# Prologue rebalancing: first x split moved to VectorE, constant loads moved to the SP queue, first mixing-bias rows from one matmul, and low-part weight splits shared out again

A Trainium2 kernel in raw Bass, reviewed for correctness before it was run.

## The reference

~~~python
import numpy as np
import jax
import jax.numpy as jnp
def _softmax(x, axis=-1):
    return jax.nn.softmax(x, axis=axis)
def _gelu(x):
    return jax.nn.gelu(x, approximate=True)
def _silu(x):
    return jax.nn.silu(x)
def _sigmoid(x):
    return jax.nn.sigmoid(x)
def _layernorm(x, axis=-1, eps=1e-05):
    m = jnp.mean(x, axis=axis, keepdims=True)
    v = jnp.var(x, axis=axis, keepdims=True)
    return (x - m) / jnp.sqrt(v + eps)
def _scatter_add(tgt, idx, src, axis=0):
    return tgt.at[idx].add(src)
def _segment_sum(src, seg, n):
    return jax.ops.segment_sum(src, seg, n)
kernel_name = 'mk_adaln_ffn_d1_seqx_r4_e15d12'
def setup_inputs(seed: int=0):
    np.random.seed(seed)
    _w = jnp.asarray
    def _rec_inputs():
        import jax
        import jax.numpy as jnp
        _rk = jax.random.key(seed)
        x = -0.000125 + 0.9999 * jax.random.normal(jax.random.fold_in(_rk, 1), (64, 64, 1024), jnp.float32)
        _lenS = 64 - jax.random.randint(jax.random.fold_in(_rk, 7), (64,), 0, max(1, 64 // 4) + 1, jnp.int32)
        _lenS2 = 64 - jax.random.randint(jax.random.fold_in(_rk, 8), (64,), 0, max(1, 64 // 4) + 1, jnp.int32)
        cond_128 = 0.0061147 + 1.02565 * jax.random.normal(jax.random.fold_in(_rk, 11), (64, 128), jnp.float32)
        return (x, cond_128)
    x, cond_128 = _rec_inputs()
    def _L0_cond_setup():
        import jax, jax.numpy as jnp
        import numpy as np
        K = 8
        T = 1.0
        D_EMBD = 128
        IN_C = 64
        OUT_C = 64
        BS = 32
        H = 1024
        HID = 128
        key = jax.random.key(seed)
        ks = jax.random.split(key, 10)
        s = lambda fan_in: 1.0 / np.sqrt(fan_in)
        return {'x': jax.random.normal(ks[0], (BS, IN_C, H), dtype=jnp.float32), 'embedding': jax.random.normal(ks[1], (BS, D_EMBD), dtype=jnp.float32), 'W0': jax.random.normal(ks[2], (D_EMBD, HID), dtype=jnp.float32) * s(D_EMBD), 'b0': jnp.zeros((HID,), dtype=jnp.float32), 'W1': jax.random.normal(ks[3], (HID, HID), dtype=jnp.float32) * s(HID), 'b1': jnp.zeros((HID,), dtype=jnp.float32), 'W2': jax.random.normal(ks[4], (HID, K), dtype=jnp.float32) * s(HID), 'b2': jnp.zeros((K,), dtype=jnp.float32), 'weight': jax.random.normal(ks[5], (K, OUT_C, IN_C, 1), dtype=jnp.float32) * s(IN_C), 'bias_k': jax.random.normal(ks[6], (K, OUT_C), dtype=jnp.float32) * 0.1}
    _L0_cond_all = _L0_cond_setup()
    _L0_cond_in = {k: v for k, v in _L0_cond_all.items() if k in ('W0', 'b0', 'W1', 'b1', 'W2', 'b2', 'weight', 'bias_k')}
    del _L0_cond_all
    def _L0_ffn_setup():
        import jax, jax.numpy as jnp
        import numpy as np
        RANKS = (8, 16, 32, 64)
        TOPK = 1
        SCALING = 1.0 / 4
        key = jax.random.key(seed)
        ks = jax.random.split(key, 7)
        D_IN, D_OUT, MAX_R, N_RANKS = (1024, 1024, 64, len(RANKS))
        B_, S_ = (4, 512)
        return {'hidden_states': jax.random.normal(ks[0], (B_, S_, D_IN), jnp.float32), 'W': jax.random.normal(ks[1], (D_OUT, D_IN), jnp.float32) * 0.02, 'b': jax.random.normal(ks[2], (D_OUT,), jnp.float32) * 0.02, 'A': jax.random.normal(ks[3], (MAX_R, D_IN), jnp.float32) * 0.02, 'B': jnp.zeros((D_OUT, MAX_R), jnp.float32) + jax.random.normal(ks[4], (D_OUT, MAX_R), jnp.float32) * 0.02, 'gate_w': jax.random.normal(ks[5], (N_RANKS, D_IN), jnp.float32) * 0.02, 'gate_b': jax.random.normal(ks[6], (N_RANKS,), jnp.float32) * 0.02}
    _L0_ffn_all = _L0_ffn_setup()
    _L0_ffn_in = {k: v for k, v in _L0_ffn_all.items() if k in ('W', 'b', 'A', 'B', 'gate_w', 'gate_b')}
    del _L0_ffn_all
    return {'x': x, 'cond_128': cond_128, 'L0_cond_W0': _L0_cond_in['W0'], 'L0_cond_b0': _L0_cond_in['b0'], 'L0_cond_W1': _L0_cond_in['W1'], 'L0_cond_b1': _L0_cond_in['b1'], 'L0_cond_W2': _L0_cond_in['W2'], 'L0_cond_b2': _L0_cond_in['b2'], 'L0_cond_weight': _L0_cond_in['weight'], 'L0_cond_bias_k': _L0_cond_in['bias_k'], 'L0_ffn_W': _L0_ffn_in['W'], 'L0_ffn_b': _L0_ffn_in['b'], 'L0_ffn_A': _L0_ffn_in['A'], 'L0_ffn_B': _L0_ffn_in['B'], 'L0_ffn_gate_w': _L0_ffn_in['gate_w'], 'L0_ffn_gate_b': _L0_ffn_in['gate_b']}
def reference(x, cond_128, L0_cond_W0, L0_cond_b0, L0_cond_W1, L0_cond_b1, L0_cond_W2, L0_cond_b2, L0_cond_weight, L0_cond_bias_k, L0_ffn_W, L0_ffn_b, L0_ffn_A, L0_ffn_B, L0_ffn_gate_w, L0_ffn_gate_b):
    import jax
    import jax.numpy as jnp
    def _L0_cond_ref(x, embedding, W0, b0, W1, b1, W2, b2, weight, bias_k):
        import jax, jax.numpy as jnp
        import numpy as np
        K = 8
        T = 1.0
        D_EMBD = 128
        IN_C = 64
        OUT_C = 64
        BS = 32
        H = 1024
        HID = 128
        h = jax.nn.gelu(embedding @ W0 + b0, approximate=False)
        h = jax.nn.gelu(h @ W1 + b1, approximate=False)
        att = jax.nn.softmax((h @ W2 + b2) / T, axis=-1)
        agg_w = jnp.einsum('bk,koi->boi', att, weight[..., 0])
        agg_b = att @ bias_k
        out = jnp.einsum('boi,bih->boh', agg_w, x) + agg_b[:, :, None]
        return out
    def _L0_ffn_ref(hidden_states, W, b, A, B, gate_w, gate_b):
        import jax, jax.numpy as jnp
        import numpy as np
        RANKS = (8, 16, 32, 64)
        TOPK = 1
        SCALING = 1.0 / 4
        bsz, seq, d_in = hidden_states.shape
        out = jnp.einsum('bsd,od->bso', hidden_states, W) + b
        x = hidden_states.reshape(-1, d_in)
        scores = x @ gate_w.T + gate_b
        probs = jax.nn.softmax(scores, axis=-1)
        routing_weights, selected = jax.lax.top_k(probs, TOPK)
        routing_weights = routing_weights / jnp.sum(routing_weights, axis=-1, keepdims=True)
        lora_outputs = jnp.stack([x @ A[:r, :].T @ B[:, :r].T for r in RANKS], axis=1)
        sel = jnp.take_along_axis(lora_outputs, selected[:, :, None], axis=1)
        final = jnp.sum(sel * routing_weights[:, :, None], axis=1)
        return out + final.reshape(bsz, seq, -1)
    x = x + _L0_ffn_ref(_L0_cond_ref(x, cond_128, L0_cond_W0, L0_cond_b0, L0_cond_W1, L0_cond_b1, L0_cond_W2, L0_cond_b2, L0_cond_weight, L0_cond_bias_k), L0_ffn_W, L0_ffn_b, L0_ffn_A, L0_ffn_B, L0_ffn_gate_w, L0_ffn_gate_b)
    return x
_drawn_inputs = setup_inputs
def setup_inputs(seed=0):
    import zlib
    import numpy as np
    out = dict(_drawn_inputs(seed))
    spreads = {'L0_cond_b0': (0.0, 0.8), 'L0_cond_b1': (0.0, 0.483), 'L0_cond_b2': (0.0, 0.445)}
    factors = {'L0_ffn_b': 2.883, 'L0_ffn_gate_w': 3.42, 'L0_ffn_gate_b': 8.0}
    for name, (base, spread) in spreads.items():
        noise = np.random.default_rng([zlib.crc32(name.encode()), seed]).standard_normal(out[name].shape)
        drawn = base * np.exp(spread * noise) if base else spread * noise
        out[name] = jnp.asarray(drawn.astype(out[name].dtype))
    for name, factor in factors.items():
        out[name] = (out[name] * factor).astype(out[name].dtype)
    return out
~~~

## The kernel before

This version passed the check below.

~~~python
from contextlib import ExitStack
import concourse.bass as bass
from concourse import mybir
F32 = mybir.dt.float32
F32R = mybir.dt.float32r
ALU = mybir.AluOpType
ACT = mybir.ActivationFunctionType
AX_X = mybir.AxisListType.X
P = 128
BANK = 512
RANKS = (8, 16, 32, 64)
def adaln_ffn(nc, x, layer0, layer12, b2, kernels, bias_k, wag, b, bt, gate_b, out):
    NB, C, H = x.shape
    O = b.shape[0]
    R = bt.shape[0]
    E = gate_b.shape[0]
    K = bias_k.shape[0]
    HID = layer0.shape[0]
    T = NB * C // P
    KC = H // P
    PAIRS = KC // 2
    RE = R + E
    NCOL = O + RE
    BANKS = 3
    CB = NCOL // BANKS
    UNROLL = 4
    ROW_BH, ROW_BL = 64, 96
    LAST_BANKS = (2, 0, 1)
    K_TRANSPOSE, K_LORA = 2, 4
    W_POOL = (1, 3, 5, 7)
    assert P == 2 * C and HID == P and NB == C and KC == 8
    assert layer0.shape[1] == NB + HID + 1 and layer12.shape[1] == HID + K + 1 and wag.shape[1] == NCOL
    assert NCOL % (2 * BANKS) == 0 and CB <= BANK and O > (BANKS - 1) * CB
    assert len(RANKS) == E and RANKS[-1] == R == C and T % UNROLL == 0 and T * K <= BANK
    x_t = x.rearrange("(t b) c h -> t (b c) h", b=2)
    out_t = out.rearrange("(t b) c h -> t (b c) h", b=2)
    with ExitStack() as ctx:
        def sb(name, shape, dt=F32):
            return ctx.enter_context(nc.sbuf_tensor(name, shape, dt))
        def sem(name):
            return ctx.enter_context(nc.semaphore(name))
        xin = sb("xin", [P, UNROLL, H])
        wraw = sb("wraw", [P, KC, NCOL])
        ysum = wraw[:, 0:2, 0:H]
        xh = sb("xh", [P, 2, H], F32R)
        xl = sb("xl", [P, 2, H], F32R)
        bias_lo = sb("bias_lo", [P, 2, 2, P])
        hb = sb("hb", [P, 2, 2 * P])
        hh = sb("hh", [P, 2, KC, P], F32R)
        hl = sb("hl", [P, 2, KC, P], F32R)
        wth = sb("wth", [P, KC, NCOL], F32R)
        wtl = sb("wtl", [P, KC, NCOL], F32R)
        bt_h = sb("bt_h", [P, O], F32R)
        bt_l = sb("bt_l", [P, O], F32R)
        aggb = sb("aggb", [P, T, P])
        ident = sb("ident", [P, P])
        kern = sb("kern", [P, C, K])
        attp = sb("attp", [P, T, K])
        prod = sb("prod", [P, C, K])
        aggw = sb("aggw", [P, C])
        bd = sb("bd", [P, 2, 2 * P], F32R)
        gbias = sb("gbias", [P, RE])
        u = sb("u", [P, RE])
        pmax = sb("pmax", [P, E])
        um = sb("um", [P, R])
        usplit = sb("usplit", [P, 2 * R])
        ut_hl = sb("ut_hl", [P, P], F32R)
        ut_h1 = sb("ut_h1", [P, P], F32R)
        cw0 = sb("cw0", [P, NB + HID + 1])
        condt, w0, b0_col = cw0[:, 0:NB], cw0[:, NB:NB + HID], cw0[:, NB + HID:]
        cw12 = sb("cw12", [P, HID + K + 1])
        w1, w2, b1_col = cw12[:, 0:HID], cw12[:, HID:HID + K], cw12[:, HID + K:]
        b2r = sb("b2r", [NB, K])
        bk = sb("bk", [K, C])
        h1t = sb("h1t", [P, NB])
        h2t = sb("h2t", [P, NB])
        logit = sb("logit", [NB, K])
        expo = sb("expo", [NB, K])
        att = sb("att", [NB, K])
        sm = sb("sm", [NB, 4])
        warm = sb("warm", [1, 2])
        attt = sb("attt", [K, NB])
        aggbn = sb("aggbn", [NB, C])
        own = sb("own", [NB, 2, T])
        attd = sb("attd", [NB, 2 * T, K])
        ones = sb("ones", [NB, C])
        own0 = sb("own0", [NB, 2, C])
        bt_raw = sb("bt_raw", [P, O])
        brow = sb("brow", [P, O])
        agg_scratch = nc.dram_tensor("agg_scratch", [NB, C], F32, kind="Internal").ap()
        p_out = ctx.enter_context(nc.psum_tensor("p_out", [P, 2, BANKS, BANK], F32))
        p_mix = ctx.enter_context(nc.psum_tensor("p_mix", [P, 2, BANK], F32))
        ps_h1 = p_out[:, 1, 0, 0:NB]
        ps_h2 = p_out[:, 1, 1, 0:NB]
        ps_logit = p_out[0:NB, 1, 0, P:P + K]
        ps_attp0 = p_out[:, 1, 1, P:P + K]
        ps_attt = p_out[0:K, 1, 2, 0:NB]
        ps_aggb0 = p_out[:, 1, 0, 2 * P:2 * P + 4 * C]
        ps_attp = p_out[:, 1, 1, 2 * P:2 * P + T * K]
        ps_aggbn = p_out[0:NB, 1, 2, P:P + C]
        s_ident = sem("s_ident")
        s_clear = sem("s_clear")
        s_cond0_in = sem("s_cond0_in")
        s_cond1_in = sem("s_cond1_in")
        s_cond2_in = sem("s_cond2_in")
        s_kern_in = sem("s_kern_in")
        s_bk_in = sem("s_bk_in")
        s_w_in = [sem(f"s_w_in{i}") for i in range(KC)]
        s_lora_in = sem("s_lora_in")
        s_gate_in = sem("s_gate_in")
        s_x_in = [sem(f"s_x_in{i}") for i in range(UNROLL)]
        s_stored = [sem(f"s_stored{i}") for i in range(2)]
        s_aggb_out = sem("s_aggb_out")
        s_aggb_in = sem("s_aggb_in")
        s_aggb0 = sem("s_aggb0")
        s_xl0 = sem("s_xl0")
        s_cond_mm = sem("s_cond_mm")
        s_gelu = sem("s_gelu")
        s_sm = sem("s_sm")
        s_exp = sem("s_exp")
        s_att = sem("s_att")
        s_attt = sem("s_attt")
        s_attd = sem("s_attd")
        s_aggbn = sem("s_aggbn")
        s_attp = sem("s_attp")
        s_wt_hi = sem("s_wt_hi")
        s_wt_lo = sem("s_wt_lo")
        s_wt_pool = sem("s_wt_pool")
        s_bt_hi = sem("s_bt_hi")
        s_bt_lo = sem("s_bt_lo")
        s_prod = sem("s_prod")
        s_aggw = sem("s_aggw")
        s_xh = sem("s_xh")
        s_bdh = sem("s_bdh")
        s_xl = sem("s_xl")
        s_mix = sem("s_mix")
        s_bias = sem("s_bias")
        s_hb = sem("s_hb")
        s_hh = sem("s_hh")
        s_hl = sem("s_hl")
        s_main = sem("s_main")
        s_chain = sem("s_chain")
        s_um = sem("s_um")
        s_ut = sem("s_ut")
        s_utc = sem("s_utc")
        s_lora = sem("s_lora")
        s_y = sem("s_y")
        CHAIN = 4
        block = ctx.enter_context(nc.Block())
        def follows(i, j, n):
            return not isinstance(i, int) or i * UNROLL + j >= n
        def run(engine, step, first):
            for t in range(1, first):
                step(0, t)
            loops = (T - 2 - first) // UNROLL
            with engine.Fori(0, loops) as i:
                for j in range(first, first + UNROLL):
                    step(i, j)
            for t in range(first + loops * UNROLL, T - 1):
                step(t // UNROLL, t % UNROLL)
        def splits(i, j):
            return not isinstance(i, int) or i * UNROLL + j + 2 < T
        def bank_columns(n):
            return slice(n * CB, min((n + 1) * CB, O))
        @block.sync
        def _(sp):
            sp.dma_start(cw0[:, :], layer0).then_inc(s_cond0_in, 16)
            sp.dma_start(xin[:, 0, :], x_t[0]).then_inc(s_x_in[0], 16)
            for k in range(KC):
                sp.dma_start(wraw[:, k, :], wag[k * P:(k + 1) * P, :]).then_inc(s_w_in[k], 16)
                if k == 3:
                    sp.dma_start(xin[:, 1, :], x_t[1]).then_inc(s_x_in[1], 16)
            sp.wait_ge(s_aggbn, 1)
            sp.dma_start(agg_scratch, aggbn[:, :]).then_inc(s_aggb_out, 16)
            sp.wait_ge(s_clear, 4)
            sp.dma_start(xin[:, 2, :], x_t[2]).then_inc(s_x_in[2], 16)
            for h in (slice(0, R), slice(R, P)):
                sp.dma_start(bt_raw[h, :], bt).then_inc(s_lora_in, 16)
            for r in (ROW_BH, ROW_BL):
                sp.dma_start(brow[r:r + 1, :], b.rearrange("(a o) -> a o", a=1)).then_inc(s_lora_in, 16)
            sp.dma_start(gbias[:, R:RE], gate_b.partition_broadcast(P)).then_inc(s_gate_in, 16)
            sp.wait_ge(s_aggb_out, 16)
            sp.dma_start(aggb[:, 2:, :].rearrange("p t n -> p (t n)"),
                         agg_scratch[4:, :].rearrange("b c -> (b c)").partition_broadcast(P)).then_inc(s_aggb_in, 16)
            sp.dma_start(xin[:, 3, :], x_t[3]).then_inc(s_x_in[3], 16)
            def store(i, j):
                sp.wait_ge(s_y, i * UNROLL + (j + 1))
                sp.dma_start(out_t[i * UNROLL + j], ysum[:, j % 2, :]).then_inc(s_stored[j % 2], 16)
            with sp.Fori(0, T // UNROLL - 1) as i:
                for j in range(UNROLL):
                    store(i, j)
                    sp.dma_start(xin[:, j, :], x_t[i * UNROLL + (j + UNROLL)]).then_inc(s_x_in[j], 16)
            for j in range(UNROLL - 1):
                store(T // UNROLL - 1, j)
            for m, n in enumerate(LAST_BANKS):
                cols = bank_columns(n)
                sp.wait_ge(s_y, T + m)
                sp.dma_start(out_t[T - 1][:, cols], ysum[:, (T - 1) % 2, cols]).then_inc(s_stored[(T - 1) % 2], 16)
            sp.wait_ge(s_stored[0], 16 * T // 2)
            sp.wait_ge(s_stored[1], 16 * (T // 2 + BANKS - 1))
        @block.gpsimd
        def _(pool):
            nc.gpsimd.memset(ident[:, :], 0.0).then_inc(s_ident, 1)
            nc.gpsimd.memset(own[:, :, :], 0.0).then_inc(s_ident, 1)
            nc.gpsimd.memset(own0[:, :, :], 0.0).then_inc(s_ident, 1)
            pool.wait_ge(s_ident, 3)
            nc.gpsimd.affine_select(out=ident[:, :], in_=ident[:, :], compare_op=ALU.not_equal, fill=1.0, base=0,
                                    pattern=[[-1, P]], channel_multiplier=1).then_inc(s_ident, 1)
            nc.gpsimd.affine_select(out=own[:, :, :], in_=own[:, :, :], compare_op=ALU.not_equal, fill=1.0, base=0,
                                    pattern=[[-1, 2], [-2, T]], channel_multiplier=1).then_inc(s_ident, 1)
            nc.gpsimd.affine_select(out=own0[:, :, :], in_=own0[:, :, :], compare_op=ALU.not_equal, fill=1.0, base=0,
                                    pattern=[[-1, 2], [0, C]], channel_multiplier=1).then_inc(s_ident, 1)
            nc.gpsimd.memset(gbias[:, :], 0.0).then_inc(s_clear, 1)
            nc.gpsimd.memset(brow[:, :], 0.0).then_inc(s_clear, 1)
            nc.gpsimd.memset(bd[:, :, :].bitcast(F32), 0.0).then_inc(s_clear, 1)
            nc.gpsimd.memset(ut_h1[:, :].bitcast(F32), 1.0).then_inc(s_clear, 1)
            def x_lo(t):
                pool.wait_ge(s_xh, t + 1)
                nc.gpsimd.tensor_tensor(xl[:, t % 2, :], xin[:, t, :], xh[:, t % 2, :].bitcast(F32),
                                        ALU.subtract).then_inc(s_xl0, 1)
            def w_lo(k):
                pool.wait_ge(s_wt_hi, k + 1)
                nc.gpsimd.tensor_tensor(wtl[:, k, :], wraw[:, k, :], wth[:, k, :].bitcast(F32),
                                        ALU.subtract).then_inc(s_wt_pool, 1)
            pool.wait_ge(s_x_in[0], 16)
            nc.gpsimd.tensor_copy(xh[:, 0, :], xin[:, 0, :]).then_inc(s_xh, 1)
            x_lo(0)
            pool.wait_ge(s_att, 1)
            nc.gpsimd.tensor_tensor(attd[:, :, :],
                                    own[:, :, :].rearrange("p d t -> p (d t)").unsqueeze(2).broadcast_to([NB, 2 * T, K]),
                                    att[:, :].unsqueeze(1).broadcast_to([NB, 2 * T, K]), ALU.mult).then_inc(s_attd, 1)
            w_lo(W_POOL[0])
            w_lo(W_POOL[1])
            x_lo(1)
            w_lo(W_POOL[2])
            w_lo(W_POOL[3])
            x_lo(2)
        @block.scalar
        def _(act):
            act.wait_ge(s_sm, 1)
            nc.scalar.activation(warm[:, 1:2], warm[:, 0:1], ACT.Gelu)
            act.dma_start(cw12[:, :], layer12).then_inc(s_cond1_in, 16)
            act.dma_start(b2r[:, :], b2.partition_broadcast(NB)).then_inc(s_cond2_in, 16)
            for h in (slice(0, C), slice(C, P)):
                act.dma_start(kern[h, :, :], kernels).then_inc(s_kern_in, 16)
            act.dma_start(bk[:, :], bias_k).then_inc(s_bk_in, 16)
            def w_hi(k):
                act.wait_ge(s_w_in[k], 16)
                nc.scalar.activation(wth[:, k, :], wraw[:, k, :], ACT.Copy).then_inc(s_wt_hi, 1)
            def x_hi(i, j):
                act.wait_ge(s_x_in[j % UNROLL], i * 16 + 16 * (j // UNROLL + 1))
                if follows(i, j, 2):
                    act.wait_ge(s_mix, i * PAIRS * UNROLL + PAIRS * (j - 1))
                nc.scalar.activation(xh[:, j % 2, :], xin[:, j % UNROLL, :], ACT.Copy).then_inc(s_xh, 1)
            def bd_hi(i, j):
                act.wait_ge(s_aggw, i * UNROLL + (j + 1))
                nc.scalar.activation(bd[0:C, j % 2, 0:C], aggw[0:C, :], ACT.Copy)
                nc.scalar.activation(bd[C:P, j % 2, C:P], aggw[C:P, :], ACT.Copy).then_inc(s_bdh, 1)
            def hidden_hi(i, j, g):
                act.wait_ge(s_hb, i * PAIRS * UNROLL + (PAIRS * j + g + 1))
                if g == 0 and follows(i, j, 2):
                    act.wait_ge(s_main, i * UNROLL + (j - 1))
                dst = hh[:, j % 2, 2 * g:2 * g + 2, :].rearrange("p k n -> p (k n)")
                nc.scalar.activation(dst, hb[:, g % 2, :], ACT.Copy).then_inc(s_hh, 1)
            def u_transposed(i, j):
                act.wait_ge(s_ut, i * UNROLL + (j + 1))
                if follows(i, j, 1):
                    act.wait_ge(s_lora, i * UNROLL + j)
                src = p_mix[:, 0, 0:P]
                nc.scalar.activation(ut_hl[:, :], src, ACT.Copy)
                nc.scalar.activation(ut_h1[0:R, :], src[0:R, :], ACT.Copy).then_inc(s_utc, 1)
            act.wait_ge(s_cond0_in, 16)
            act.wait_ge(s_cond_mm, 1)
            nc.scalar.activation(h1t[:, :], ps_h1, ACT.Gelu, bias=b0_col).then_inc(s_gelu, 1)
            act.wait_ge(s_cond1_in, 16)
            act.wait_ge(s_cond_mm, 2)
            nc.scalar.activation(h2t[:, :], ps_h2, ACT.Gelu, bias=b1_col).then_inc(s_gelu, 1)
            nc.scalar.activation(warm[:, 1:2], warm[:, 0:1], ACT.Exp)
            act.wait_ge(s_sm, 4)
            nc.scalar.activation(expo[:, :], logit[:, :], ACT.Exp, bias=sm[:, 1:2],
                                 accum_out=sm[:, 2:3]).then_inc(s_exp, 1)
            w_hi(0)
            w_hi(1)
            act.wait_ge(s_clear, 4)
            bd_hi(0, 0)
            w_hi(2)
            hidden_hi(0, 0, 0)
            hidden_hi(0, 0, 1)
            w_hi(3)
            hidden_hi(0, 0, 2)
            hidden_hi(0, 0, 3)
            act.wait_ge(s_xh, 1)
            x_hi(0, 1)
            w_hi(4)
            bd_hi(0, 1)
            for k in range(5, KC):
                w_hi(k)
            x_hi(0, 2)
            for g in range(PAIRS):
                hidden_hi(0, 1, g)
                if g == 1:
                    bd_hi(0, 2)
            act.wait_ge(s_lora_in, 16 * 4)
            nc.scalar.activation(bt_h[:, :], bt_raw[:, :], ACT.Copy).then_inc(s_bt_hi, 1)
            nc.scalar.activation(bt_l[R:P, :], brow[R:P, :], ACT.Copy).then_inc(s_bt_hi, 1)
            def step(i, j):
                hidden_hi(i, j + 1, 0)
                u_transposed(i, j - 1)
                if splits(i, j):
                    x_hi(i, j + 2)
                    bd_hi(i, j + 2)
                for g in range(1, PAIRS):
                    hidden_hi(i, j + 1, g)
            run(act, step, 2)
            u_transposed(0, T - 2)
            u_transposed(0, T - 1)
        @block.vector
        def _(dve):
            def w_lo(k):
                dve.wait_ge(s_wt_hi, k + 1)
                nc.vector.tensor_tensor(wtl[:, k, :], wraw[:, k, :], wth[:, k, :].bitcast(F32),
                                        ALU.subtract).then_inc(s_wt_lo, 1)
            def mixing_weights(i, j, weights=None):
                t = i * UNROLL + j
                weights = attp[:, t, :] if weights is None else weights
                nc.vector.tensor_tensor(prod[:, :, :], kern[:, :, :], weights.unsqueeze(1).broadcast_to([P, C, K]),
                                        ALU.mult).then_inc(s_prod, 1)
                dve.wait_ge(s_prod, t + 1)
                nc.vector.reduce_sum(aggw[:, :], prod[:, :, :], AX_X).then_inc(s_aggw, 1)
            def bd_lo(i, j):
                dve.wait_ge(s_bdh, i * UNROLL + (j + 1))
                for h in (slice(0, C), slice(C, P)):
                    last = nc.vector.tensor_tensor(bd[h, j % 2, P + h.start:P + h.stop], aggw[h, :],
                                                   bd[h, j % 2, h].bitcast(F32), ALU.subtract)
                last.then_inc(s_xl, 1)
            def x_lo(i, j):
                dve.wait_ge(s_xh, i * UNROLL + (j + 1))
                nc.vector.tensor_tensor(xl[:, j % 2, :], xin[:, j % UNROLL, :], xh[:, j % 2, :].bitcast(F32),
                                        ALU.subtract)
            def hidden(i, j, g):
                done = i * PAIRS * UNROLL + (PAIRS * j + g + 1)
                dve.wait_ge(s_mix, done)
                bias = aggb[:, i * UNROLL + j, :].unsqueeze(1).broadcast_to([P, 2, P])
                pair = p_mix[:, g % 2, :].rearrange("p (k a n) -> p a k n", k=2, a=2)
                nc.vector.tensor_tensor(bias_lo[:, g % 2, :, :], pair[:, 1], bias, ALU.add).then_inc(s_bias, 1)
                dve.wait_ge(s_bias, done)
                nc.vector.tensor_tensor(hb[:, g % 2, :].rearrange("p (k n) -> p k n", k=2), pair[:, 0],
                                        bias_lo[:, g % 2, :, :], ALU.add).then_inc(s_hb, 1)
            def hidden_lo(i, j, g):
                dve.wait_ge(s_hh, i * PAIRS * UNROLL + (PAIRS * j + g + 1))
                hs = hh[:, j % 2, 2 * g:2 * g + 2, :].rearrange("p k n -> p (k n)")
                ls = hl[:, j % 2, 2 * g:2 * g + 2, :].rearrange("p k n -> p (k n)")
                nc.vector.tensor_tensor(ls, hb[:, g % 2, :], hs.bitcast(F32), ALU.subtract).then_inc(s_hl, 1)
            def residual(i, j):
                dve.wait_ge(s_lora, i * UNROLL + (j + 1))
                if follows(i, j, 2):
                    dve.wait_ge(s_stored[j % 2], i * 16 * (UNROLL // 2) + 16 * (j // 2))
                full = (BANKS - 1) * CB
                nc.vector.tensor_tensor(ysum[:, j % 2, 0:full].rearrange("p (a n) -> p a n", n=CB),
                                        p_out[:, j % 2, 0:BANKS - 1, 0:CB],
                                        xin[:, j % UNROLL, 0:full].rearrange("p (a n) -> p a n", n=CB), ALU.add)
                nc.vector.tensor_tensor(ysum[:, j % 2, full:O], p_out[:, j % 2, BANKS - 1, 0:O - full],
                                        xin[:, j % UNROLL, full:O], ALU.add).then_inc(s_y, 1)
            def last_residual():
                q, slot = (T - 1) % 2, (T - 1) % UNROLL
                dve.wait_ge(s_stored[q], 16 * (T // 2 - 1))
                for m, n in enumerate(LAST_BANKS):
                    cols = bank_columns(n)
                    dve.wait_ge(s_lora, T + m)
                    nc.vector.tensor_tensor(ysum[:, q, cols], p_out[:, q, n, 0:cols.stop - cols.start],
                                            xin[:, slot, cols], ALU.add).then_inc(s_y, 1)
            def route(i, j):
                done = i * CHAIN * UNROLL + CHAIN * j
                dve.wait_ge(s_main, i * UNROLL + (j + 1))
                nc.vector.tensor_tensor(u[:, :], p_out[:, j % 2, BANKS - 1, CB - RE:CB], gbias[:, :],
                                        ALU.add).then_inc(s_chain, 1)
                dve.wait_ge(s_chain, done + 1)
                for e in range(1, E):
                    last = nc.vector.reduce_max(pmax[:, e:e + 1], u[:, R:R + e + 1], AX_X)
                last.then_inc(s_chain, 1)
                dve.wait_ge(s_chain, done + 2)
                nc.vector.tensor_copy(um[:, 0:RANKS[0]], u[:, 0:RANKS[0]])
                for e in range(1, E):
                    cols = slice(RANKS[e - 1], RANKS[e])
                    before = u[:, R:R + 1] if e == 1 else pmax[:, e - 1:e]
                    last = nc.vector.scalar_tensor_tensor(
                        out=um[:, cols], in0=before.broadcast_to([P, RANKS[e] - RANKS[e - 1]]),
                        scalar=pmax[:, E - 1:E], in1=u[:, cols], op0=ALU.is_lt, op1=ALU.mult)
                last.then_inc(s_chain, 1)
                dve.wait_ge(s_chain, done + 3)
                if follows(i, j, 1):
                    dve.wait_ge(s_ut, i * UNROLL + j)
                nc.vector.tensor_copy(usplit[:, 0:R].bitcast(F32R), um[:, :]).then_inc(s_chain, 1)
                dve.wait_ge(s_chain, done + 4)
                nc.vector.tensor_tensor(usplit[:, R:2 * R], um[:, :], usplit[:, 0:R], ALU.subtract).then_inc(s_um, 1)
            nc.vector.memset(warm[:, :], 0.0).then_inc(s_sm, 1)
            nc.vector.memset(ones[:, :], 1.0)
            dve.wait_ge(s_cond2_in, 16)
            dve.wait_ge(s_cond_mm, 3)
            nc.vector.tensor_tensor(logit[:, :], ps_logit, b2r[:, :], ALU.add).then_inc(s_sm, 1)
            dve.wait_ge(s_sm, 2)
            nc.vector.reduce_max(sm[:, 0:1], logit[:, :], AX_X).then_inc(s_sm, 1)
            dve.wait_ge(s_sm, 3)
            nc.vector.tensor_scalar_mul(sm[:, 1:2], sm[:, 0:1], -1.0).then_inc(s_sm, 1)
            dve.wait_ge(s_exp, 1)
            nc.vector.reciprocal(sm[:, 3:4], sm[:, 2:3]).then_inc(s_sm, 1)
            dve.wait_ge(s_sm, 5)
            nc.vector.tensor_scalar(att[:, :], expo[:, :], sm[:, 3:4], None, ALU.mult).then_inc(s_att, 1)
            dve.wait_ge(s_kern_in, 16 * 2)
            dve.wait_ge(s_cond_mm, 4)
            mixing_weights(0, 0, ps_attp0)
            dve.wait_ge(s_cond_mm, 5)
            nc.vector.tensor_copy(attt[:, :], ps_attt).then_inc(s_attt, 1)
            bd_lo(0, 0)
            dve.wait_ge(s_cond_mm, 6)
            nc.vector.tensor_copy(aggb[:, 0:2, :].rearrange("p t n -> p (t n)"), ps_aggb0).then_inc(s_aggb0, 1)
            dve.wait_ge(s_aggb0, 1)
            hidden(0, 0, 0)
            hidden(0, 0, 1)
            hidden_lo(0, 0, 0)
            w_lo(0)
            hidden_lo(0, 0, 1)
            hidden(0, 0, 2)
            hidden(0, 0, 3)
            w_lo(2)
            hidden_lo(0, 0, 2)
            hidden_lo(0, 0, 3)
            dve.wait_ge(s_cond_mm, 7)
            nc.vector.tensor_copy(aggbn[:, :], ps_aggbn).then_inc(s_aggbn, 1)
            dve.wait_ge(s_cond_mm, 8)
            nc.vector.tensor_copy(attp[:, :, :].rearrange("p t k -> p (t k)"), ps_attp).then_inc(s_attp, 1)
            dve.wait_ge(s_attp, 1)
            mixing_weights(0, 1)
            w_lo(4)
            bd_lo(0, 1)
            w_lo(6)
            hidden(0, 1, 0)
            hidden(0, 1, 1)
            hidden_lo(0, 1, 0)
            mixing_weights(0, 2)
            hidden_lo(0, 1, 1)
            hidden(0, 1, 2)
            hidden(0, 1, 3)
            bd_lo(0, 2)
            hidden_lo(0, 1, 2)
            hidden_lo(0, 1, 3)
            dve.wait_ge(s_bt_hi, 1)
            nc.vector.tensor_tensor(bt_l[0:R, :], bt_raw[0:R, :], bt_h[0:R, :].bitcast(F32),
                                    ALU.subtract).then_inc(s_bt_lo, 1)
            dve.wait_ge(s_bt_hi, 2)
            nc.vector.tensor_tensor(bt_l[ROW_BL:ROW_BL + 1, :], brow[ROW_BL:ROW_BL + 1, :],
                                    bt_l[ROW_BL:ROW_BL + 1, :].bitcast(F32), ALU.subtract).then_inc(s_bt_lo, 1)
            dve.wait_ge(s_gate_in, 16)
            dve.wait_ge(s_aggb_in, 16)
            def step(i, j):
                route(i, j - 1)
                hidden(i, j + 1, 0)
                if splits(i, j):
                    mixing_weights(i, j + 2)
                hidden_lo(i, j + 1, 0)
                hidden(i, j + 1, 1)
                if splits(i, j):
                    x_lo(i, j + 2)
                    bd_lo(i, j + 2)
                hidden_lo(i, j + 1, 1)
                hidden(i, j + 1, 2)
                residual(i, j - 1)
                hidden_lo(i, j + 1, 2)
                hidden(i, j + 1, 3)
                hidden_lo(i, j + 1, 3)
            run(dve, step, 3)
            route(0, T - 2)
            residual(0, T - 2)
            route(0, T - 1)
            last_residual()
        @block.tensor
        def _(pe):
            def mix(i, j, k):
                g, q = k // 2, j % 2
                if k == 0:
                    pe.wait_ge(s_xl, i * UNROLL + (j + 1))
                if k == 0 and not follows(i, j, 3):
                    pe.wait_ge(s_xl0, j + 1)
                if k % 2 == 0 and (g >= 2 or follows(i, j, 1)):
                    pe.wait_ge(s_hb, i * PAIRS * UNROLL + (PAIRS * j + g - 1))
                if k == 4 and follows(i, j, 2):
                    pe.wait_ge(s_utc, i * UNROLL + (j - 1))
                cols = slice(k * P, (k + 1) * P)
                at = k % 2 * 2 * P
                nc.tensor.matmul(p_mix[:, g % 2, at:at + 2 * P], xh[:, q, cols], bd[:, q, :], start=True, stop=False)
                last = nc.tensor.matmul(p_mix[:, g % 2, at:at + P], xl[:, q, cols], bd[:, q, 0:P],
                                        start=False, stop=True)
                if k % 2 == 1:
                    last.then_inc(s_mix, 1)
            def main(i, j, k, bank_range=range(BANKS)):
                q = j % 2
                for m, (h, w) in enumerate(((hh, wth), (hh, wtl), (hl, wth))):
                    for n in bank_range:
                        last = nc.tensor.matmul(p_out[:, q, n, 0:CB], h[:, q, k, :], w[:, k, n * CB:(n + 1) * CB],
                                                start=k == 0 and m == 0, stop=k == KC - 1 and m == 2)
                if k == KC - 1 and BANKS - 1 in bank_range:
                    last.then_inc(s_main, 1)
            def transpose_u(i, j):
                pe.wait_ge(s_um, i * UNROLL + (j + 1))
                nc.tensor.transpose(p_mix[:, 0, 0:P], usplit[:, :], ident[:, :]).then_inc(s_ut, 1)
            def lora(i, j, bank_range=range(BANKS)):
                pe.wait_ge(s_utc, i * UNROLL + (j + 1))
                for n in bank_range:
                    cols = bank_columns(n)
                    o = p_out[:, j % 2, n, 0:cols.stop - cols.start]
                    nc.tensor.matmul(o, ut_hl[:, :], bt_h[:, cols], start=False, stop=False, skip_group_check=True)
                    last = nc.tensor.matmul(o, ut_h1[:, :], bt_l[:, cols], start=False, stop=True,
                                            skip_group_check=True)
                last.then_inc(s_lora, 1)
            pe.wait_ge(s_cond0_in, 16)
            nc.tensor.matmul(ps_h1, w0, condt, start=True, stop=True).then_inc(s_cond_mm, 1)
            pe.wait_ge(s_gelu, 1)
            pe.wait_ge(s_cond1_in, 16)
            nc.tensor.matmul(ps_h2, w1, h1t[:, :], start=True, stop=True).then_inc(s_cond_mm, 1)
            pe.wait_ge(s_gelu, 2)
            nc.tensor.matmul(ps_logit, h2t[:, :], w2, start=True, stop=True).then_inc(s_cond_mm, 1)
            pe.wait_ge(s_ident, 6)
            pe.wait_ge(s_att, 1)
            nc.tensor.matmul(ps_attp0, own0[:, :, :].rearrange("b d c -> b (d c)"), att[:, :],
                             start=True, stop=True).then_inc(s_cond_mm, 1)
            nc.tensor.transpose(ps_attt, att[:, :], ident[0:NB, 0:NB]).then_inc(s_cond_mm, 1)
            pe.wait_ge(s_attt, 1)
            pe.wait_ge(s_bk_in, 16)
            for m in range(4):
                last = nc.tensor.matmul(ps_aggb0[:, m * C:(m + 1) * C], attt[:, m:m + 1].broadcast_to([K, P]),
                                        bk[:, :], start=True, stop=True)
            last.then_inc(s_cond_mm, 1)
            nc.tensor.matmul(ps_aggbn, attt[:, :], bk[:, :], start=True, stop=True).then_inc(s_cond_mm, 1)
            pe.wait_ge(s_attd, 1)
            for d in range(2):
                last = nc.tensor.matmul(ps_attp[d * C:(d + 1) * C, :], ones[:, :],
                                        attd[:, d * T:(d + 1) * T, :].rearrange("b t k -> b (t k)"),
                                        start=True, stop=True)
            last.then_inc(s_cond_mm, 1)
            for k in range(KC // 2):
                mix(0, 0, k)
            for k in range(KC):
                if k < 2:
                    mix(0, 0, KC // 2 + 2 * k)
                    mix(0, 0, KC // 2 + 2 * k + 1)
                if k >= KC // 2:
                    mix(0, 1, 2 * k - KC)
                    mix(0, 1, 2 * k - KC + 1)
                if k % 2 == 0:
                    pe.wait_ge(s_hl, k // 2 + 1)
                pe.wait_ge(s_wt_hi, k + 1)
                if k in W_POOL:
                    pe.wait_ge(s_wt_pool, W_POOL.index(k) + 1)
                else:
                    pe.wait_ge(s_wt_lo, k + 1 - sum(c < k for c in W_POOL))
                main(0, 0, k)
            pe.wait_ge(s_aggbn, 1)
            pe.wait_ge(s_attp, 1)
            def step(i, j):
                for k in range(KC):
                    mix(i, j + 1, k)
                    if k % 2 == 0:
                        pe.wait_ge(s_hl, i * PAIRS * UNROLL + (PAIRS * j + k // 2 + 1))
                    if k == 0 and follows(i, j, 2):
                        pe.wait_ge(s_y, i * UNROLL + (j - 1))
                    main(i, j, k)
                    if k == K_TRANSPOSE:
                        pe.wait_ge(s_hb, i * PAIRS * UNROLL + (PAIRS * j + PAIRS + 1))
                        transpose_u(i, j - 1)
                    if k == K_LORA and not follows(i, j, 2):
                        pe.wait_ge(s_bt_lo, 2)
                    if k == K_LORA:
                        lora(i, j - 1)
            run(pe, step, 2)
            pe.wait_ge(s_y, T - 2)
            for m, n in enumerate(LAST_BANKS):
                for k in range(KC):
                    if m == 0 and k % 2 == 0:
                        pe.wait_ge(s_hl, PAIRS * (T - 1) + k // 2 + 1)
                    main(0, T - 1, k, (n,))
                if m == 0:
                    transpose_u(0, T - 2)
                if m == 1:
                    lora(0, T - 2)
            pe.wait_ge(s_utc, T - 1)
            transpose_u(0, T - 1)
            for n in LAST_BANKS:
                lora(0, T - 1, (n,))
def kernel(**inputs):
    import numpy as np
    import concourse.bacc as bacc
    from concourse.bass_utils import run_bass_kernel_spmd
    layer = {name: inputs[f"L0_cond_{name}"] for name in ("W0", "b0", "W1", "b1", "W2", "b2", "weight", "bias_k")}
    ffn = {name: inputs[f"L0_ffn_{name}"] for name in ("W", "b", "A", "B", "gate_w", "gate_b")}
    laid_out = {
        "x": inputs["x"],
        "layer0": np.concatenate([inputs["cond_128"].T, layer["W0"], layer["b0"][:, None]], axis=1),
        "layer12": np.concatenate([layer["W1"], layer["W2"], layer["b1"][:, None]], axis=1),
        "b2": layer["b2"],
        "kernels": np.transpose(layer["weight"][..., 0], (2, 1, 0)),
        "bias_k": layer["bias_k"],
        "wag": np.concatenate([ffn["W"].T, ffn["A"].T, ffn["gate_w"].T], axis=1),
        "b": ffn["b"],
        "bt": ffn["B"].T,
        "gate_b": ffn["gate_b"],
    }
    nc = bacc.Bacc("TRN2", target_bir_lowering=False, num_devices=1)
    arrays, args = {}, []
    for name, a in laid_out.items():
        a = np.ascontiguousarray(a)
        arrays[f"in_{name}"] = a
        args.append(nc.dram_tensor(f"in_{name}", a.shape, mybir.dt.from_np(a.dtype), kind="ExternalInput").ap())
    shape = inputs["x"].shape
    args.append(nc.dram_tensor("out_0", shape, F32, kind="ExternalOutput").ap())
    adaln_ffn(nc, *args)
    result = run_bass_kernel_spmd(nc, [arrays], core_ids=[0])
    return result.results[0]["out_0"]
~~~

## The change

The change shortens the start-up phase before the steady loop. SP now issues the small constant loads. VectorE rounds the first x tile in place of GpSimd, and GpSimd takes the low part of weight chunk 0. The first four bias rows come from one matmul of `ones[0:K, :]` against a VectorE product `attbk`, replacing four broadcast matmuls. The first mixing matmuls are issued before the less urgent `ps_aggbn` and `ps_attp` products, and the ScalarE and VectorE prologues are reordered to match.

~~~diff
--- before.py
+++ after.py
@@ -26,9 +26,9 @@
     UNROLL = 4
     ROW_BH, ROW_BL = 64, 96
     LAST_BANKS = (2, 0, 1)
     K_TRANSPOSE, K_LORA = 2, 4
-    W_POOL = (1, 3, 5, 7)
+    W_POOL = (0, 1, 3, 5, 7)
     assert P == 2 * C and HID == P and NB == C and KC == 8
     assert layer0.shape[1] == NB + HID + 1 and layer12.shape[1] == HID + K + 1 and wag.shape[1] == NCOL
     assert NCOL % (2 * BANKS) == 0 and CB <= BANK and O > (BANKS - 1) * CB
     assert len(RANKS) == E and RANKS[-1] == R == C and T % UNROLL == 0 and T * K <= BANK
@@ -82,9 +82,10 @@
         attt = sb("attt", [K, NB])
         aggbn = sb("aggbn", [NB, C])
         own = sb("own", [NB, 2, T])
         attd = sb("attd", [NB, 2 * T, K])
-        ones = sb("ones", [NB, C])
+        ones = sb("ones", [NB, P])
+        attbk = sb("attbk", [K, 4, C])
         own0 = sb("own0", [NB, 2, C])
         bt_raw = sb("bt_raw", [P, O])
         brow = sb("brow", [P, O])
         agg_scratch = nc.dram_tensor("agg_scratch", [NB, C], F32, kind="Internal").ap()
@@ -120,8 +121,9 @@
         s_exp = sem("s_exp")
         s_att = sem("s_att")
         s_attt = sem("s_attt")
         s_attd = sem("s_attd")
+        s_attbk = sem("s_attbk")
         s_aggbn = sem("s_aggbn")
         s_attp = sem("s_attp")
         s_wt_hi = sem("s_wt_hi")
         s_wt_lo = sem("s_wt_lo")
@@ -165,18 +167,22 @@
         @block.sync
         def _(sp):
             sp.dma_start(cw0[:, :], layer0).then_inc(s_cond0_in, 16)
             sp.dma_start(xin[:, 0, :], x_t[0]).then_inc(s_x_in[0], 16)
+            sp.dma_start(b2r[:, :], b2.partition_broadcast(NB)).then_inc(s_cond2_in, 16)
+            for h in (slice(0, C), slice(C, P)):
+                sp.dma_start(kern[h, :, :], kernels).then_inc(s_kern_in, 16)
+            sp.dma_start(bk[:, :], bias_k).then_inc(s_bk_in, 16)
             for k in range(KC):
                 sp.dma_start(wraw[:, k, :], wag[k * P:(k + 1) * P, :]).then_inc(s_w_in[k], 16)
-                if k == 3:
+                if k == 2:
                     sp.dma_start(xin[:, 1, :], x_t[1]).then_inc(s_x_in[1], 16)
             sp.wait_ge(s_aggbn, 1)
             sp.dma_start(agg_scratch, aggbn[:, :]).then_inc(s_aggb_out, 16)
-            sp.wait_ge(s_clear, 4)
             sp.dma_start(xin[:, 2, :], x_t[2]).then_inc(s_x_in[2], 16)
             for h in (slice(0, R), slice(R, P)):
                 sp.dma_start(bt_raw[h, :], bt).then_inc(s_lora_in, 16)
+            sp.wait_ge(s_clear, 4)
             for r in (ROW_BH, ROW_BL):
                 sp.dma_start(brow[r:r + 1, :], b.rearrange("(a o) -> a o", a=1)).then_inc(s_lora_in, 16)
             sp.dma_start(gbias[:, R:RE], gate_b.partition_broadcast(P)).then_inc(s_gate_in, 16)
             sp.wait_ge(s_aggb_out, 16)
@@ -221,30 +227,24 @@
             def w_lo(k):
                 pool.wait_ge(s_wt_hi, k + 1)
                 nc.gpsimd.tensor_tensor(wtl[:, k, :], wraw[:, k, :], wth[:, k, :].bitcast(F32),
                                         ALU.subtract).then_inc(s_wt_pool, 1)
-            pool.wait_ge(s_x_in[0], 16)
-            nc.gpsimd.tensor_copy(xh[:, 0, :], xin[:, 0, :]).then_inc(s_xh, 1)
             x_lo(0)
             pool.wait_ge(s_att, 1)
             nc.gpsimd.tensor_tensor(attd[:, :, :],
                                     own[:, :, :].rearrange("p d t -> p (d t)").unsqueeze(2).broadcast_to([NB, 2 * T, K]),
                                     att[:, :].unsqueeze(1).broadcast_to([NB, 2 * T, K]), ALU.mult).then_inc(s_attd, 1)
             w_lo(W_POOL[0])
             w_lo(W_POOL[1])
             x_lo(1)
-            w_lo(W_POOL[2])
-            w_lo(W_POOL[3])
+            for k in W_POOL[2:]:
+                w_lo(k)
             x_lo(2)
         @block.scalar
         def _(act):
             act.wait_ge(s_sm, 1)
             nc.scalar.activation(warm[:, 1:2], warm[:, 0:1], ACT.Gelu)
             act.dma_start(cw12[:, :], layer12).then_inc(s_cond1_in, 16)
-            act.dma_start(b2r[:, :], b2.partition_broadcast(NB)).then_inc(s_cond2_in, 16)
-            for h in (slice(0, C), slice(C, P)):
-                act.dma_start(kern[h, :, :], kernels).then_inc(s_kern_in, 16)
-            act.dma_start(bk[:, :], bias_k).then_inc(s_bk_in, 16)
             def w_hi(k):
                 act.wait_ge(s_w_in[k], 16)
                 nc.scalar.activation(wth[:, k, :], wraw[:, k, :], ACT.Copy).then_inc(s_wt_hi, 1)
             def x_hi(i, j):
@@ -285,13 +285,13 @@
             bd_hi(0, 0)
             w_hi(2)
             hidden_hi(0, 0, 0)
             hidden_hi(0, 0, 1)
-            w_hi(3)
+            act.wait_ge(s_xh, 1)
+            x_hi(0, 1)
             hidden_hi(0, 0, 2)
             hidden_hi(0, 0, 3)
-            act.wait_ge(s_xh, 1)
-            x_hi(0, 1)
+            w_hi(3)
             w_hi(4)
             bd_hi(0, 1)
             for k in range(5, KC):
                 w_hi(k)
@@ -394,8 +394,10 @@
                 dve.wait_ge(s_chain, done + 4)
                 nc.vector.tensor_tensor(usplit[:, R:2 * R], um[:, :], usplit[:, 0:R], ALU.subtract).then_inc(s_um, 1)
             nc.vector.memset(warm[:, :], 0.0).then_inc(s_sm, 1)
             nc.vector.memset(ones[:, :], 1.0)
+            dve.wait_ge(s_x_in[0], 16)
+            nc.vector.tensor_copy(xh[:, 0, :], xin[:, 0, :]).then_inc(s_xh, 1)
             dve.wait_ge(s_cond2_in, 16)
             dve.wait_ge(s_cond_mm, 3)
             nc.vector.tensor_tensor(logit[:, :], ps_logit, b2r[:, :], ALU.add).then_inc(s_sm, 1)
             dve.wait_ge(s_sm, 2)
@@ -409,25 +411,27 @@
             dve.wait_ge(s_kern_in, 16 * 2)
             dve.wait_ge(s_cond_mm, 4)
             mixing_weights(0, 0, ps_attp0)
             dve.wait_ge(s_cond_mm, 5)
+            dve.wait_ge(s_bk_in, 16)
+            nc.vector.tensor_tensor(attbk[:, :, :], ps_attt[:, 0:4].unsqueeze(2).broadcast_to([K, 4, C]),
+                                    bk[:, :].unsqueeze(1).broadcast_to([K, 4, C]), ALU.mult).then_inc(s_attbk, 1)
             nc.vector.tensor_copy(attt[:, :], ps_attt).then_inc(s_attt, 1)
             bd_lo(0, 0)
             dve.wait_ge(s_cond_mm, 6)
             nc.vector.tensor_copy(aggb[:, 0:2, :].rearrange("p t n -> p (t n)"), ps_aggb0).then_inc(s_aggb0, 1)
             dve.wait_ge(s_aggb0, 1)
             hidden(0, 0, 0)
             hidden(0, 0, 1)
             hidden_lo(0, 0, 0)
-            w_lo(0)
             hidden_lo(0, 0, 1)
             hidden(0, 0, 2)
             hidden(0, 0, 3)
-            w_lo(2)
+            dve.wait_ge(s_cond_mm, 7)
+            nc.vector.tensor_copy(aggbn[:, :], ps_aggbn).then_inc(s_aggbn, 1)
             hidden_lo(0, 0, 2)
             hidden_lo(0, 0, 3)
-            dve.wait_ge(s_cond_mm, 7)
-            nc.vector.tensor_copy(aggbn[:, :], ps_aggbn).then_inc(s_aggbn, 1)
+            w_lo(2)
             dve.wait_ge(s_cond_mm, 8)
             nc.vector.tensor_copy(attp[:, :, :].rearrange("p t k -> p (t k)"), ps_attp).then_inc(s_attp, 1)
             dve.wait_ge(s_attp, 1)
             mixing_weights(0, 1)
@@ -523,23 +527,21 @@
             pe.wait_ge(s_att, 1)
             nc.tensor.matmul(ps_attp0, own0[:, :, :].rearrange("b d c -> b (d c)"), att[:, :],
                              start=True, stop=True).then_inc(s_cond_mm, 1)
             nc.tensor.transpose(ps_attt, att[:, :], ident[0:NB, 0:NB]).then_inc(s_cond_mm, 1)
+            pe.wait_ge(s_attbk, 1)
+            nc.tensor.matmul(ps_aggb0, ones[0:K, :], attbk[:, :, :].rearrange("k b c -> k (b c)"),
+                             start=True, stop=True).then_inc(s_cond_mm, 1)
+            for k in range(KC // 2):
+                mix(0, 0, k)
             pe.wait_ge(s_attt, 1)
-            pe.wait_ge(s_bk_in, 16)
-            for m in range(4):
-                last = nc.tensor.matmul(ps_aggb0[:, m * C:(m + 1) * C], attt[:, m:m + 1].broadcast_to([K, P]),
-                                        bk[:, :], start=True, stop=True)
-            last.then_inc(s_cond_mm, 1)
             nc.tensor.matmul(ps_aggbn, attt[:, :], bk[:, :], start=True, stop=True).then_inc(s_cond_mm, 1)
             pe.wait_ge(s_attd, 1)
             for d in range(2):
-                last = nc.tensor.matmul(ps_attp[d * C:(d + 1) * C, :], ones[:, :],
+                last = nc.tensor.matmul(ps_attp[d * C:(d + 1) * C, :], ones[:, 0:C],
                                         attd[:, d * T:(d + 1) * T, :].rearrange("b t k -> b (t k)"),
                                         start=True, stop=True)
             last.then_inc(s_cond_mm, 1)
-            for k in range(KC // 2):
-                mix(0, 0, k)
             for k in range(KC):
                 if k < 2:
                     mix(0, 0, KC // 2 + 2 * k)
                     mix(0, 0, KC // 2 + 2 * k + 1)
~~~

## The check

The check is the build for the chip, then a run in the instruction-level simulator with its race detector on. The run must end, and the outputs must be finite and agree with the reference within bounds. The ways it can end:

A. it passes
B. a data race: two accesses to the same memory (SBUF, PSUM or DRAM) that nothing orders, a PSUM bank conflict among them
C. a semaphore race: a wait that different increments can meet, or an increment or clear that is not ordered with a wait and can change what the wait sees
D. deadlock or hang: instructions wait on each other for ever, whether the build finds the cycle, the simulator stops, or the run times out
E. NaN or inf turns up in an output or on the way
F. wrong values: finite, but they differ from the reference by more than the check allows
G. a read of memory that was never written or still holds another tile's data, or an access out of bounds
H. the build refuses the kernel: no space, an operand or instruction that the hardware rules do not allow, or a check of the builder such as low-precision accumulation
I. the chip stops the program with an error

## The review, before the run

**Least trusted: `own` on GpSimd.** Pool writes `own` with an `affine_select` (the fifth `s_ident` increment). It later reads `own` in the `attd` `tensor_tensor`. Its only wait on `s_ident` is `pool.wait_ge(s_ident, 3)`, which covers the three memsets and none of the selects.

Before the change, Pool itself ran `nc.gpsimd.tensor_copy(xh[:, 0, :], ...)`. The wait in `x_lo(0)`, `pool.wait_ge(s_xh, t + 1)`, was then a wait on Pool's own later instruction. That also proved the earlier selects complete.

The copy is now on VectorE, so the same wait observes VectorE only. The remaining wait before `attd` is `s_att >= 1`. Its chain back:
- VectorE waits on `s_x_in[0]`, `s_cond2_in`, `s_cond_mm` 3, its own `s_sm`, and `s_exp`.
- PE up to its third product waits on `s_cond0_in`, `s_gelu` and `s_cond1_in`.
- ScalarE up to `s_exp` waits on `s_sm`, `s_cond0_in`, `s_cond1_in` and `s_cond_mm`.

None of these observes `s_ident`, `s_clear` or `s_xl0`. PE's `pe.wait_ge(s_ident, 6)` comes after the logit product, and ScalarE's `s_clear` wait comes after `s_exp`. The write and read of `own` therefore have only Pool program order between them.

The Trainium skill's GPSIMD Engine Reference says consecutive Pool instructions are not a barrier and completion gates only what waits on a semaphore. Its measured stale case is across cores, whereas here reader and writer use the same partitions. The select also issues six instructions earlier, so the values would probably be right.

The kernel nevertheless guards its other same-engine read-after-write cases (`s_ident` 3, `s_sm`, `s_prod`, `s_bias`, `s_chain`, `s_aggb0`, `s_attp`). The `s_ident` guard is there even though two instructions separate each memset from its select. That suggests the detector wants an observed completion.

**Checked and found ordered**
- `xh[:, 0]`: VectorE increments `s_xh`, Pool reads it, and PE waits on `s_xl0`. ScalarE's overwrite in `x_hi(0, 2)` waits for `s_mix` 4. `act.wait_ge(s_xh, 1)` keeps the two incrementing engines in order.
- `bk`: PE's direct wait is gone, but VectorE waits on `s_bk_in` before `attbk`, and PE waits on `s_attbk`.
- `ones`: the memset precedes `attbk` on VectorE, and PE waits on `s_attbk`.
- `ps_attt`: both VectorE reads precede `s_attt`. PE waits on it before writing `ps_aggbn` in the same bank.
- `ps_attp0` is read before `s_attt`, so the later `ps_attp` write to that bank is safe. `ps_aggb0` has bank (1,0) to itself by then. The early mixes write only `p_mix`.
- `s_cond_mm` keeps its order: `ps_aggb0` 6, `ps_aggbn` 7, `ps_attp` 8.
- `s_wt_pool`: chunks 0, 1, 3, 5, 7 give counts 1 to 5. `s_wt_lo`: chunks 2, 4, 6 give 3-2=1, 5-3=2, 7-4=3. Issue order matches on both engines.
- `ysum` aliases `wraw` chunks 0 and 1. Pool's reads of both reach PE through `s_wt_pool`, then the residual through `s_lora`.
- `s_clear` still precedes the `brow` and `gbias` loads. The loads moved above it touch only `xin` and `bt_raw`, which nobody clears.
- Deadlock: mixes 0 to 3 need `s_xl` 1 and `s_xl0` 1, neither of which needs `ps_aggbn` or `ps_attp`. Mixes 4/5 and 6/7 need `s_hb` 1 and 2. `w_lo(2)` needs `s_wt_hi` 3, posted before `hidden_hi(0, 0, 0)`. No cycle.
- Shapes: [8,128] against [8,256] gives [128,256] in columns 256 to 511 of one bank. The product has one PSUM input.
- Numerics: `att*bk` in fp32, summed against ones.
- SBUF: about 208,240 bytes per partition against about 212,800, so it fits.
- The steady loop is unchanged.

Chances: A 0.28, B 0.64, C 0.02, D 0.01, E 0.005, F 0.015, G 0.01, H 0.015, I 0.005.
Forecast: B.

## The result

The version failed with a data race.

~~~text
RaceCondition: Single-core race (core 0)
READ(own) without proper synchronization with prior op WRITE(own) which is Pool instruction #10, but this READ is only synchronized with Pool instructions through #7.
Prior Instruction I-169 :  PL TensorScalarAffineSelect out=[dt.float32@own_set:[[64, 64], [1, 64]]] in=[R[Pool_val_1065353216_170], dt.float32@own_set:[[64, 64], [1, 64]]] base=0 pattern=[[-1, 2], [-2, 32]] channel_multiplier=1 compare_op=AluOpType.not_equal fill_value=nan  update:S[s_ident]++1
Current Instruction I-182 :  PL TensorTensor wait:S[s_att]>=1 out=[dt.float32@attd_set:[[512, 64], [1, 512]]] in=[dt.float32@own_set:[[64, 64], [1, 64], [0, 8]], dt.float32@att_set:[[8, 64], [0, 64], [1, 8]]] op=AluOpType.mult  update:S[s_attd]++1
~~~

## The repair

A later version passed the same check. Against the failing version:

~~~diff
--- before.py
+++ after.py
@@ -229,6 +229,7 @@
                 nc.gpsimd.tensor_tensor(wtl[:, k, :], wraw[:, k, :], wth[:, k, :].bitcast(F32),
                                         ALU.subtract).then_inc(s_wt_pool, 1)
             x_lo(0)
+            pool.wait_ge(s_ident, 6)
             pool.wait_ge(s_att, 1)
             nc.gpsimd.tensor_tensor(attd[:, :, :],
                                     own[:, :, :].rearrange("p d t -> p (d t)").unsqueeze(2).broadcast_to([NB, 2 * T, K]),
~~~

## Why

The fault lies between two instructions that Pool issues itself. The second `affine_select` writes `own` in place and increments `s_ident`; this is the message's "Prior Instruction I-169". The product into `attd` reads `own`; this is "Current Instruction I-182", with `wait:S[s_att]>=1`.

Pool's only wait on `s_ident` before that read is `pool.wait_ge(s_ident, 3)`, placed after the three memsets. It proves the memsets complete and says nothing of the three selects issued after it. The selects raise `s_ident` to 6, and no later Pool line in the failing version waits on `s_ident` at all.

The earlier version had no such wait either, yet it passed. There Pool ran `nc.gpsimd.tensor_copy(xh[:, 0, :], xin[:, 0, :]).then_inc(s_xh, 1)` after the selects. Then `x_lo(0)` waited with `pool.wait_ge(s_xh, t + 1)`, which is 1. The increment that met it came from a Pool instruction later than the `own` select, so meeting it also counted as having seen the select. The ordering of `own` rested on a wait meant for `xh`.

The change removes the two Pool lines and puts the copy on VectorE, behind `dve.wait_ge(s_x_in[0], 16)`. The wait in `x_lo(0)` keeps its text and value but is now met by VectorE. VectorE's copy depends only on a load, so the wait carries no knowledge of Pool.

The other wait, `pool.wait_ge(s_att, 1)`, does not help. `s_att` follows from the logit product through `s_cond_mm` 3, the softmax steps on `s_sm`, and `s_exp`. PE's `pe.wait_ge(s_ident, 6)` comes after the logit product, and ScalarE's `act.wait_ge(s_clear, 4)` comes after the Exp that raises `s_exp`. No link in the chain had seen the selects.

Hence the message: the write is Pool instruction #10 and the read is "only synchronized with Pool instructions through #7". The message does not name #7. It fits the last of the memsets, the newest Pool work that the wait for 3 covers, but the numbering is not shown.

The repair is one line, `pool.wait_ge(s_ident, 6)`, before the product. Six is the total of three memsets and three selects, nothing else increments `s_ident`, and so the value cannot be reached until the `own` select has completed. All six increments come from instructions earlier in Pool's own queue, none of which waits on anything later, so the wait cannot deadlock.

This cures the ordering. It waits on the producer's completion instead of restoring the accidental link through `xh`. No other line of the failing version was altered and the repaired one passed, so the moved loads, the `attbk` product, the reordered mixes and the new `W_POOL` played no part.

The evidence does not settle whether the values of `attd` would have been wrong in the failing version, because the run stopped at the race. Waiting for 5 instead of 6, or placing the wait directly after the selects, is not among the runs shown.

## On a chip

Probably only the checker objects, though this is not settled. The Trainium skill's GPSIMD Engine Reference describes stale reads where a Pool instruction reads partitions that a different core wrote in the preceding one; here writer and reader both cover partitions 0 to 63 of `own`, so each core reads its own share, and six Pool instructions lie between them. No chip run is shown, and nothing shown promises that order without a semaphore.

## The review in hindsight

The review named the exact pair of instructions and chose the right letter. The deciding step was asking what the moved `tensor_copy` had proved besides `xh`: the wait in `x_lo(0)` "was then a wait on Pool's own later instruction". It then followed `s_att` back through VectorE, PE and ScalarE and found that none of them had observed `s_ident` by that point. That closed the only other route by which the order could have been carried.

Reading the kernel's other same-engine waits, such as `pool.wait_ge(s_ident, 3)`, as a sign that the detector wants an observed completion was also borne out.

One small slip: "The select also issues six instructions earlier". Six Pool instructions lie between the `own` select and the product (one select, four memsets, one subtract), so it issues seven earlier. The forecast does not depend on it.

## What to carry to other kernels

When an instruction moves to another engine, list every wait that its semaphore increment used to meet, and ask what else that wait proved about the old engine's earlier work. A wait with unchanged text and value can lose an ordering that an unrelated buffer relied on. For each same-engine write and later read, check for a wait between them that cannot be met before the write's own increment, or before that of a later compute instruction on that engine; a DMA issued from the engine or a trailing nop does not count. If there is none, add a wait on the producer's semaphore, at a count that it cannot reach without the write's increment and that needs no increment issued after the wait.
